# Two-layer cross-attention network with a top-2 low-rank expert feed-forward block

A Trainium2 kernel in Tile, and a series of changes to it. Each change is traced through the code, then its result is given.

The kernel splits the 2048 rows of x into eight half-blocks of 256 rows, and runs each through layer-0 attention, an MLP, an expert feed-forward block and layer 1. Each phase is a Python generator, and `weave` interleaves the generators by rank, by estimated times and by the prerequisites listed in `streams`; this interleaving fixes the traced order. Operands of most matmuls are split into a high and a low part, so that three matmuls approximate one fp32 product in PSUM; ScalarE and VectorE evacuate PSUM, and together with GpSimd they split and normalise. SBUF work tiles rotate through a few slots per tag (`SLOTS`), and PSUM gives two banks to each of the tags "t", "m", "e" and "acc". Tile derives the semaphores from the tile accesses, and the prerequisites bound how many tiles of a tag are live together.

## The inputs

The reference program's inputs, by name, type and shape:

~~~text
x: float32 [2, 1024, 256]
ctx_768: float32 [2, 64, 192]
L0_xattn_Wq: float32 [256, 256]
L0_xattn_bq: float32 [256]
L0_xattn_Wk: float32 [192, 256]
L0_xattn_bk: float32 [256]
L0_xattn_Wv: float32 [192, 256]
L0_xattn_bv: float32 [256]
L0_xattn_W1: float32 [256, 512]
L0_xattn_b1: float32 [512]
L0_xattn_W2: float32 [512, 256]
L0_xattn_b2: float32 [256]
L0_ffn_wi: float32 [1024, 256]
L0_ffn_bi: float32 [1024]
L0_ffn_wo: float32 [256, 1024]
L0_ffn_bo: float32 [256]
L0_ffn_lora_A: float32 [8, 16, 256]
L0_ffn_lora_B: float32 [8, 1024, 16]
L0_ffn_gate_w: float32 [8, 256]
L0_ffn_gate_b: float32 [8]
L1_xattn_Wq: float32 [256, 256]
L1_xattn_bq: float32 [256]
L1_xattn_Wk: float32 [192, 256]
L1_xattn_bk: float32 [256]
L1_xattn_Wv: float32 [192, 256]
L1_xattn_bv: float32 [256]
L1_ffn_weight: float32 [256, 256]
L1_ffn_disha: float32 [64, 256]
~~~

## The kernel

This version passes the check below.

~~~python
from contextlib import ExitStack
import concourse.bass as bass
import concourse.tile as tile
from concourse import mybir
from concourse._compat import with_exitstack
F32 = mybir.dt.float32
F32R = mybir.dt.float32r
F16 = mybir.dt.float16
BF16 = mybir.dt.bfloat16
AF = mybir.ActivationFunctionType
ALU = mybir.AluOpType
AX = mybir.AxisListType
P = 128
D = 256
DC = D // P
TD = 192
M = 64
H = 16
DH = D // H
NP = H // 2
VW = 2 * DH + 2
NE = 8
R = 16
GU = NE + NE * R
FF = 1024
FC = FF // P
F1 = 512 // P
NT = 4
TB = NT * P
TH = TB // 2
EPS = 1e-5
F32_MIN = 2.0**-126
KS = (P, TD - P)
PK = 3 * 32
PKS = PK + 4
SHIFT = 40.0
@with_exitstack
def xattn_ffn_kernel(ctx: ExitStack, tc: tile.TileContext, a: dict, out):
    nc = tc.nc
    B = 2
    NB = 4
    BLK_PER_B = NB // B
    x_r = a["x"].rearrange("b s d -> (b s) d").rearrange("(n p t) d -> n p t d", n=NB, t=NT)
    out_r = out.rearrange("b s d -> (b s) d").rearrange("(n p t) d -> n p t d", n=NB, t=NT)
    const = ctx.enter_context(tc.tile_pool(name="const", bufs=1))
    xp = ctx.enter_context(tc.tile_pool(name="xp", bufs=1))
    small = ctx.enter_context(tc.tile_pool(name="small", bufs=2))
    work = ctx.enter_context(tc.tile_pool(name="work", bufs=1))
    psum = ctx.enter_context(tc.tile_pool(name="psum", bufs=1, space=bass.MemoryType.PSUM))
    def c_tile(shape, name, dt=F32):
        return const.tile(shape, dt, tag=name, name=name)
    SLOTS = {"ax": 6, "ex": 4, "u": 4, "qp": 2, "e16": 6, "mh": 8, "eh": 4, "t2": 3, "d": 2, "xn": 3, "gu": 2, "o": 2, "cx": 2}
    BANKS = {"t": 2, "m": 2, "e": 2, "acc": 2}
    def w_tile(shape, tag, name, dt=F32):
        return work.tile(shape, dt, tag=tag, name=name, bufs=SLOTS[tag])
    def s_tile(shape, tag, dt=F32):
        return small.tile(shape, dt, tag=tag, name=tag)
    def g_tile(shape, tag, dt=F32):
        return small.tile(shape, dt, tag=tag, name=tag, bufs=1)
    def p_tile(tag, shape=None, dt=F32):
        return psum.tile(shape or [P, 512], dt, tag=tag, name=tag, bufs=BANKS[tag])
    v, s, g = nc.vector, nc.scalar, nc.gpsimd
    xs = {}
    def half_of(ap, hb):
        return ap[hb // 2][:, hb % 2 * 2 : hb % 2 * 2 + 2]
    XB = 7
    def load_x(hb):
        xs[hb] = xp.tile([P, 2, D], F32, tag="x", name=f"x{hb}", bufs=XB)
        nc.sync.dma_start(out=xs[hb], in_=half_of(x_r, hb))
    def load_c(name, shape, eng=None):
        t = c_tile(shape, name)
        (eng or nc.sync).dma_start(out=t, in_=a[name])
        return t
    def load_bcast(name, n, eng=None):
        t = c_tile([P, n], name)
        (eng or nc.gpsimd).dma_start(out=t, in_=a[name].partition_broadcast(P))
        return t
    def alloc_split(name, cols):
        return c_tile([P, cols], name + "_h", F32R), c_tile([P, cols], name + "_l", F32R)
    def load_split(name, parts, eng):
        hi, lo = parts
        cols = hi.shape[1]
        for k in range(0, cols, 512):
            e = min(cols, k + 512)
            raw = w_tile([P, 512], "t2", "raw")[:, 0 : e - k]
            nc.sync.dma_start(out=raw, in_=a[name][:, k:e])
            if eng == "v":
                v.tensor_copy(hi[:, k:e], raw)
            else:
                s.copy(hi[:, k:e], raw)
            g.tensor_tensor(lo[:, k:e], raw, hi[:, k:e].bitcast(F32), ALU.subtract)
            yield 0, 700
    def lo_of(dst, src, hi):
        v.tensor_tensor(dst, src, hi.bitcast(F32), ALU.subtract)
    def mm3(pm, A, Bm, start=True, stop=True):
        (ah, al), (bh, bl) = A, Bm
        nc.tensor.matmul(pm, lhsT=ah, rhs=bh, start=start, stop=False)
        nc.tensor.matmul(pm, lhsT=ah, rhs=bl, start=False, stop=False)
        nc.tensor.matmul(pm, lhsT=al, rhs=bh, start=False, stop=stop)
    def cut(parts, lo, hi):
        return tuple(y[:, lo:hi] for y in parts)
    def normalise(xt):
        stats = s_tile([P, 2, 6], "stats")
        mv = s_tile([P, 2, 2], "mv")
        for t in range(2):
            v.bn_stats(stats[:, t, :], xt[:, t, :])
            v.bn_aggr(mv[:, t, :], stats[:, t, :])
        rstd = s_tile([P, 2], "rstd")
        g.tensor_scalar(rstd, mv[:, :, 1], EPS, None, ALU.add)
        g.tensor_tensor(rstd, rstd, mhalf, ALU.pow)
        xn = w_tile([P, 2, D], "xn", "xn")
        for t in range(2):
            v.tensor_scalar(
                xn[:, t], xt[:, t, :], mv[:, t, 0:1], rstd[:, t : t + 1], ALU.subtract, ALU.mult
            )
        return xn
    def transposed(src, hi, lo):
        pt = p_tile("t", [P, 2, DC, P])
        for t in range(2):
            for c in range(DC):
                nc.tensor.transpose(pt[:, t, c], src[:, t, c * P : (c + 1) * P], ident)
        s.copy(hi, pt)
        lo_of(lo, pt, hi)
    def t_tiles(tag):
        r = [w_tile([P, DC, 2, P], tag, "xT", F32R) for _ in range(2)]
        return r, [x.rearrange("p c t q -> p t c q") for x in r]
    def key_proj(ctxd, wk, bk, dst):
        for hc in range(DC):
            pm = p_tile("m")
            for c, k in enumerate(KS):
                nc.tensor.matmul(
                    pm[:, 0:P].rearrange("p (b m) -> p b m", b=B),
                    lhsT=wk[0:k, c, hc * P : (hc + 1) * P],
                    rhs=ctxd[0:k, c, :].rearrange("p (b j m) -> p b j m", b=B, j=2)[:, :, 0, :],
                    start=(c == 0), stop=(c == 1),
                )
            s.activation(dst[:, hc], pm[:, 0:P], AF.Identity, bias=bk[:, hc : hc + 1])
    def setup0():
        ctxw = w_tile([P, 2, 2 * P + 2 * D], "qp", "ctxw")
        nc.scalar.dma_start(out=ctxw, in_=a["ctxw"])
        ctxd, awk, awv = (
            ctxw[:, :, 0 : 2 * P], ctxw[:, :, 2 * P : 2 * P + D], ctxw[:, :, 2 * P + D :]
        )
        shrow = w_tile([P, 2 * M], "t2", "shrow")
        nc.scalar.dma_start(out=shrow[PK:PKS], in_=a["shrow"])
        v.tensor_copy(
            kp[PK:PKS].rearrange("q c p b j m -> q (c p b) (j m)"),
            shrow[PK:PKS].unsqueeze(1).to_broadcast([4, 4 * DC * B, 2 * M]),
        )
        kd = w_tile([P, DC, B, 2, M], "cx", "kd")
        g.memset(kd, 0.0)
        akT = w_tile([P, DC, P], "cx", "akT")
        key_proj(ctxd, awk, abk, akT)
        yield 3000, 1000
        for j in range(2):
            r = slice(j * M, (j + 1) * M)
            v.tensor_copy(kd[r, :, :, j, :], akT[r].rearrange("p c (b m) -> p c b m", b=B))
        kdh = w_tile([P, DC, B, 2, M], "t2", "kdh", F16)
        kdl = w_tile([P, DC, B, 2, M], "t2", "kdl", F16)
        v.tensor_copy(kdh, kd)
        v.tensor_tensor(kdl, kd, kdh, ALU.subtract)
        for c in range(DC):
            for t, src in enumerate((kdh, kdh, kdl)):
                nc.sync.dma_start(
                    out=kp[t * 32 : t * 32 + 32, c].rearrange("q p b j m -> q p (b j m)"),
                    in_=src[:, c].rearrange("q b j m -> q (b j m)"),
                )
        yield 0, 3000
        abv_bc = w_tile([P, D], "gu", "abv_bc")
        nc.gpsimd.dma_start(out=abv_bc, in_=a["abv"].partition_broadcast(P))
        for b in range(B):
            vblk = w_tile([P, NP, VW], "t2", "vblk")
            g.memset(vblk, 0.0)
            for j in range(2):
                g.memset(vblk[j * M : (j + 1) * M, :, 2 * DH + j : 2 * DH + j + 1], 1.0)
            pm = p_tile("m")
            for c, k in enumerate(KS):
                nc.tensor.matmul(
                    pm[:, 0:D], lhsT=ctxd[0:k, c, b * P : (b + 1) * P], rhs=awv[0:k, c, :],
                    start=(c == 0), stop=(c == 1),
                )
            pv = pm[:, 0:D].rearrange("q (p j d) -> q p j d", j=2, d=DH)
            bv = abv_bc.rearrange("q (p j d) -> q p j d", j=2, d=DH)
            for j in range(2):
                r = slice(j * M, (j + 1) * M)
                v.tensor_tensor(
                    vblk[r, :, j * DH : (j + 1) * DH], pv[r, :, j, :], bv[r, :, j, :], ALU.add
                )
            for i in range(3):
                v.tensor_copy(v3[i][:, b], vblk)
                if i < 2:
                    v.tensor_tensor(vblk, vblk, v3[i][:, b], ALU.subtract)
        yield 3000, 0
    os, qs = {}, {}
    def att_q(n):
        xt = xs[n]
        xn = normalise(xt)
        yield 0, 3500
        g.tensor_tensor(xt, xt, ab2_bc.unsqueeze(1).to_broadcast([P, 2, D]), ALU.add)
        xT, xT_tc = t_tiles("ax")
        transposed(xn, *xT_tc)
        yield 436, 1500
        qT = [w_tile([P, DC, TH], "ax", "qT", F16) for _ in range(2)]
        for hc in range(DC):
            pm = p_tile("m")[:, 0:TH]
            for c in range(DC):
                mm3(
                    pm, cut(awq, c * D + hc * P, c * D + hc * P + P),
                    tuple(x[:, c].rearrange("p t q -> p (t q)") for x in xT), c == 0, c == DC - 1,
                )
            s.activation(qT[0][:, hc], pm, AF.Identity, bias=abq[:, hc : hc + 1])
            v.scalar_tensor_tensor(
                qT[1][:, hc], pm, abq[:, hc : hc + 1], qT[0][:, hc], ALU.add, ALU.subtract
            )
            yield 654, 0
        qp = w_tile([P, 4, DC, TH], "qp", "qp", F16)
        for t, i in enumerate((0, 1, 0)):
            nc.sync.dma_start(
                out=qp[t * 32 : t * 32 + 32].rearrange("q p c t -> q p (c t)"),
                in_=qT[i].rearrange("q c t -> q (c t)"),
            )
        qs[n] = qp
        yield 0, 4000
    def att(n):
        b, qp = n // 2 // BLK_PER_B, qs.pop(n)
        mx = s_tile([P, DC, 2, 2, 4], "mx")
        for c in range(DC):
            for t in range(2):
                pm = p_tile("m")
                for pp in range(4):
                    nc.tensor.matmul(
                        pm[:, pp * P : pp * P + P],
                        lhsT=qp[0:PK, pp, c, t * P : (t + 1) * P],
                        rhs=kp[0:PK, c, pp, b].rearrange("q j m -> q (j m)"),
                        start=True, stop=True,
                    )
                v.tensor_reduce(
                    mx[:, c, t].rearrange("q j p -> q p j"),
                    pm.rearrange("q (p j m) -> q p j m", j=2, m=M), AX.X, ALU.max,
                )
                yield 428, 300
        mx = mx.rearrange("q c t j p -> q (c t) (j p)")
        ms = s_tile([P, 2 * DC, 2, 8], "ms", F16)
        v.tensor_scalar(ms[:, :, 0], mx, -SHIFT, None, ALU.add)
        v.scalar_tensor_tensor(
            ms[:, :, 1], mx, -SHIFT, ms[:, :, 0], ALU.add, ALU.subtract
        )
        yield 0, 800
        pt = p_tile("t", [P, 2 * DC, P], F16)
        for i in range(2 * DC):
            nc.tensor.transpose(
                pt[0:16, i, :], ms[:, i].rearrange("q i h -> q (i h)"), ident16
            )
        mT = w_tile([16, TB], "t2", "mT", F16)
        s.copy(mT, pt[0:16].rearrange("p t q -> p (t q)"))
        nc.sync.dma_start(
            out=qp[PK:PKS].rearrange("q p c t -> q p (c t)"), in_=mT
        )
        yield 436, 3000
        o = w_tile([P, 2, D], "o", "o")
        for c in range(DC):
            ee = []
            for p2 in range(2):
                pm = p_tile("m")
                for i in range(2):
                    pp = p2 * 2 + i
                    nc.tensor.matmul(
                        pm[:, i * TH : i * TH + TH],
                        lhsT=kp[0:PKS, c, pp, b].rearrange("q j m -> q (j m)"),
                        rhs=qp[0:PKS, pp, c], start=True, stop=True,
                    )
                e = w_tile([P, TB], "t2", "e32")
                e1 = w_tile([P, TB], "e16", "e1", F16)
                e2 = w_tile([P, TB], "e16", "e2", F16)
                s.activation(e, pm, AF.Exp, scale=1.0 / DH**0.5)
                s.activation(e1, pm, AF.Exp, scale=1.0 / DH**0.5)
                v.tensor_tensor(e2, e, e1, ALU.subtract)
                ee += [(e1[:, i * TH : i * TH + TH], e2[:, i * TH : i * TH + TH]) for i in range(2)]
                yield 216, 800
            yield 0, 500
            pm = p_tile("m")
            for t in range(2):
                av = pm[:, t * 4 * VW : (t + 1) * 4 * VW].rearrange("p (h w) -> p h w", w=VW)
                cols = slice(t * P, (t + 1) * P)
                for pp, (e1, e2) in enumerate(ee):
                    terms = [(e1, 0), (e1, 1), (e1, 2), (e2, 0), (e2, 1)]
                    for i, (y, k) in enumerate(terms):
                        nc.tensor.matmul(
                            av[:, pp, :], lhsT=y[:, cols], rhs=v3[k][:, b, c * 4 + pp, :],
                            start=(i == 0), stop=(i == len(terms) - 1),
                        )
                rec = s_tile([P, 4, 2], "rec")
                v.reciprocal(rec, av[:, :, 2 * DH : VW])
                v.tensor_tensor(
                    o[:, t, c * P : (c + 1) * P].rearrange("q (p j d) -> q p j d", j=2, d=DH),
                    av[:, :, 0 : 2 * DH].rearrange("q p (j d) -> q p j d", j=2),
                    rec.unsqueeze(3).to_broadcast([P, 4, 2, DH]),
                    ALU.mult,
                )
            yield 1120, 0
        os[n] = o
        yield 0, 600
    def mlp(n):
        o, xt = os.pop(n), xs[n]
        oT, oT_tc = t_tiles("ax")
        transposed(o, *oT_tc)
        yield 436, 1500
        h1 = []
        for fc in range(F1):
            pm = p_tile("m")[:, 0:TH]
            for c in range(DC):
                mm3(
                    pm, cut(aw1, c * 512 + fc * P, c * 512 + fc * P + P),
                    tuple(x[:, c].rearrange("p t q -> p (t q)") for x in oT), c == 0, c == DC - 1,
                )
            h = w_tile([P, TH], "t2", "hr")
            hh = w_tile([P, TH], "mh", "h1h", F32R)
            hl = w_tile([P, TH], "mh", "h1l", F32R)
            s.activation(h, pm, AF.Relu, bias=ab1[:, fc : fc + 1])
            v.tensor_copy(hh, h)
            g.tensor_tensor(hl, h, hh.bitcast(F32), ALU.subtract)
            h1.append((hh, hl))
            yield 654, 0
        yield 0, 1200
        pm = p_tile("m", [P, 2, D])
        for t in range(2):
            for fc in range(F1):
                mm3(
                    pm[:, t], cut(h1[fc], t * P, t * P + P), cut(aw2, fc * D, fc * D + D),
                    fc == 0, fc == F1 - 1,
                )
        v.tensor_tensor(xt, pm, xt, ALU.add)
        yield 2616, 700
    ex, tails = {}, {}
    def exp_norm(n):
        k, half = n // 2, n % 2
        if half == 0:
            ex[k] = (
                [w_tile([P, DC, TB], "ex", "exT", F32R) for _ in range(2)],
                s_tile([P, NT, NE], "logits"), w_tile([P, NT, NE * R], "gu", "gu"),
            )
        xT, logits, gu = ex[k]
        xn = normalise(xs[n])
        yield 0, 3500
        hs = slice(half * TH, half * TH + TH)
        transposed(xn, *(x[:, :, hs].rearrange("p c (t q) -> p t c q", t=2) for x in xT))
        yield 436, 1500
        pm = p_tile("m")
        pg = pm[:, 0 : 2 * GU].rearrange("p (t n) -> p t n", n=GU)
        for t in range(2):
            q = half * TH + t * P
            for c in range(DC):
                mm3(
                    pg[:, t], tuple(x[:, c, q : q + P] for x in xT), cut(gu_w, c * GU, c * GU + GU),
                    c == 0, c == DC - 1,
                )
        ts = slice(half * 2, half * 2 + 2)
        v.tensor_tensor(
            logits[:, ts], pg[:, :, 0:NE], gb_bc.unsqueeze(1).to_broadcast([P, 2, NE]), ALU.add
        )
        s.copy(gu[:, ts], pg[:, :, NE:GU])
        yield 1300, 600
    def exp_head(n):
        xT, logits, gu = ex[n]
        sc = g_tile([P, NT, NE], "sc")
        def b_e(x):
            return x.unsqueeze(2).to_broadcast([P, NT, NE])
        m0, ssum, rs = (g_tile([P, NT], k) for k in ("m0", "ssum", "rs"))
        v.tensor_reduce(m0, logits, AX.X, ALU.max)
        v.tensor_tensor(sc, logits, b_e(m0), ALU.subtract)
        s.activation(sc, sc, AF.Exp)
        yield 0, 600
        v.tensor_reduce(ssum, sc, AX.X, ALU.add)
        v.reciprocal(rs, ssum)
        v.tensor_tensor(sc, sc, b_e(rs), ALU.mult)
        v.scalar_tensor_tensor(sc, sc, F32_MIN, sc, ALU.is_ge, ALU.mult)
        def pick(x, name):
            m, mw = (g_tile([P, NT], k + name) for k in ("m", "mw"))
            eq, pk = (g_tile([P, NT, NE], k + name) for k in ("eq", "pk"))
            v.tensor_reduce(m, x, AX.X, ALU.max)
            v.tensor_tensor(eq, x, b_e(m), ALU.is_equal)
            v.tensor_tensor(eq, eq, first, ALU.mult)
            v.tensor_reduce(mw, eq, AX.X, ALU.max)
            v.tensor_tensor(pk, eq, b_e(mw), ALU.is_equal)
            return pk
        k1 = pick(sc, "1")
        yield 0, 500
        s2 = g_tile([P, NT, NE], "s2")
        v.scalar_tensor_tensor(s2, k1, -2.0, sc, ALU.mult, ALU.add)
        k2 = pick(s2, "2")
        kd2 = g_tile([P, NT, NE], "kd2")
        v.tensor_tensor(kd2, k2, k1, ALU.subtract)
        ks = g_tile([P, NT, NE], "ks")
        vs = s_tile([P, NT], "vs")
        v.tensor_tensor(ks, k1, k2, ALU.add)
        v.tensor_tensor(ks, ks, sc, ALU.mult)
        v.tensor_reduce(vs, ks, AX.X, ALU.add)
        us = [w_tile([P, NT, NE * R], "gu", "u"), gu]
        for u, kk in zip(us, (k1, kd2)):
            g.tensor_tensor(
                *(y.rearrange("p t (e r) -> p t e r", r=R) for y in (u, gu)),
                kk.unsqueeze(3).to_broadcast([P, NT, NE, R]), ALU.mult,
            )
        ex[n] = xT, us, vs
        yield 0, 2500
    def exp_u(n):
        xT, us, vs = ex[n]
        uT = []
        for u in us:
            pt = p_tile("t")
            for t in range(NT):
                nc.tensor.transpose(pt[:, t * P : t * P + P], u[:, t], ident)
            uh = w_tile([P, TB], "u", "uTh", F32R)
            ul = w_tile([P, TB], "u", "uTl", F32R)
            s.copy(uh, pt)
            lo_of(ul, pt, uh)
            uT.append((uh, ul))
            yield 436, 500
        ex[n] = xT, uT, vs
    def exp_dense(n, halves=(0, 1)):
        xT, uT, vs = ex[n]
        q0, q1 = halves[0] * TH, halves[-1] * TH + TH
        W = q1 - q0
        pe = W / 512 * 216
        acc = [p_tile("acc", [P, 2, D]) for _ in halves]
        hs = {}
        def up(fc):
            f = fc * P
            pb = p_tile("e")[:, 0:W]
            mm3(pb, cut(lb, f, f + P), cut(uT[1], q0, q1))
            d = w_tile([P, TB], "d", "d")[:, 0:W]
            s.copy(d, pb)
            yield 3 * pe, 0
            pa = p_tile("e")[:, 0:W]
            for c in range(DC):
                mm3(
                    pa, cut(wi, c * FF + f, c * FF + f + P), tuple(x[:, c, q0:q1] for x in xT),
                    c == 0, False,
                )
            mm3(pa, cut(lb, f, f + P), cut(uT[0], q0, q1), False, True)
            r1 = w_tile([P, TB], "t2", "r1")[:, 0:W]
            s.activation(r1, pa, AF.Relu, bias=bi[:, fc : fc + 1])
            v.scalar_tensor_tensor(d, pa, bi[:, fc : fc + 1], d, ALU.add, ALU.add)
            v.scalar_tensor_tensor(r1, d, 0.0, r1, ALU.max, ALU.add)
            hh = w_tile([P, TB], "eh", "h2h", F32R)[:, 0:W]
            hl = w_tile([P, TB], "eh", "h2l", F32R)[:, 0:W]
            s.copy(hh, r1)
            g.tensor_tensor(hl, r1, hh.bitcast(F32), ALU.subtract)
            hs[fc] = hh, hl
            yield 9 * pe, 0
        def down(fc):
            hh, hl = hs.pop(fc)
            for t in range(2 * len(halves)):
                cols = slice(t * P, t * P + P)
                pm = acc[t // 2][:, t % 2, :]
                for i, (x, w) in enumerate(((hh, wo[0]), (hh, wo[1]), (hl, wo[0]))):
                    nc.tensor.matmul(
                        pm, lhsT=x[:, cols], rhs=w[:, fc * D : fc * D + D],
                        start=(fc == 0 and i == 0 and t % 2 == 0), stop=(fc == FC - 1 and i == 2),
                        skip_group_check=True,
                    )
                if t % 2:
                    yield 654, 0
        LAG = 1
        for fc in range(FC):
            yield from up(fc)
            if fc == 1:
                for h in halves:
                    for t in range(2):
                        xt, gt = xs[2 * n + h][:, t, :], vs[:, h * 2 + t : h * 2 + t + 1]
                        v.scalar_tensor_tensor(xt, bo_bc, gt, xt, ALU.mult, ALU.add)
            if fc >= LAG:
                yield from down(fc - LAG)
        def tail():
            for fc in range(FC - LAG, FC):
                yield from down(fc)
            for i, h in enumerate(halves):
                for t in range(2):
                    xt, gt = xs[2 * n + h][:, t, :], vs[:, h * 2 + t : h * 2 + t + 1]
                    v.scalar_tensor_tensor(xt, acc[i][:, t, :], gt, xt, ALU.mult, ALU.add)
            yield 0, 500
        tails[n, halves] = tail()
    def exp_tail(n, halves=(0, 1)):
        yield from tails.pop((n, halves))
    L1 = {}
    def setup1():
        gkh, gkl = alloc_split("gk", DC * P)
        cvh, cvl = alloc_split("cv", B * D)
        gh, gl = alloc_split("gT", DC * D)
        bqk = c_tile([P, P], "bqk")
        cwk, cwv, cwqT = (w_tile([P, 2, D], "ex", f"cw{i}") for i in range(3))
        for i, w in enumerate((cwk, cwv, cwqT)):
            nc.sync.dma_start(
                out=w, in_=a["cw"][:, i * 2 * D : (i + 1) * 2 * D].rearrange("p (c n) -> p c n", c=2)
            )
        ctxd = w_tile([P, 2, 2 * P], "u", "ctxd")
        nc.sync.dma_start(out=ctxd, in_=a["ctxw"][:, :, 0 : 2 * P])
        yield 0, 3000
        ckT = w_tile([P, DC, P], "u", "ckT")
        key_proj(ctxd, cwk, cbk, ckT)
        yield 900, 1000
        gk = w_tile([P, DC * P], "eh", "gk_raw")
        for dc in range(DC):
            pm = p_tile("m")
            for hc in range(DC):
                nc.tensor.matmul(
                    pm[:, 0:P], lhsT=cwqT[:, hc, dc * P : dc * P + P], rhs=ckT[:, hc],
                    start=(hc == 0), stop=(hc == DC - 1),
                )
            s.copy(gk[:, dc * P : dc * P + P], pm[:, 0:P])
        yield 900, 1000
        v.tensor_copy(gkh, gk)
        lo_of(gkl, gk, gkh)
        bq_bc = w_tile([P, DC, P], "eh", "bq_bc")
        for hc in range(DC):
            v.tensor_copy(bq_bc[:, hc], cbq[:, hc : hc + 1].to_broadcast([P, P]))
        pm = p_tile("m")
        for hc in range(DC):
            nc.tensor.matmul(
                pm[:, 0:P], lhsT=bq_bc[:, hc], rhs=ckT[:, hc], start=(hc == 0), stop=(hc == DC - 1)
            )
        s.copy(bqk, pm[:, 0:P])
        yield 500, 500
        cv = w_tile([P, B * D], "u", "cv_raw")
        cbv2 = w_tile([P, D], "cx", "cbv2")
        nc.gpsimd.dma_start(out=cbv2, in_=a["cbv"].partition_broadcast(P))
        for b in range(B):
            pm = p_tile("m")
            for c, k in enumerate(KS):
                nc.tensor.matmul(
                    pm[:, 0:D], lhsT=ctxd[0:k, c, b * P : (b + 1) * P], rhs=cwv[0:k, c, :],
                    start=(c == 0), stop=(c == 1),
                )
            v.tensor_tensor(cv[:, b * D : b * D + D], pm[:, 0:D], cbv2, ALU.add)
        v.tensor_copy(cvh, cv)
        lo_of(cvl, cv, cvh)
        yield 1700, 1000
        gT = w_tile([P, DC, D], "eh", "gT")
        dis = w_tile([P, D], "u", "dis")
        nc.sync.dma_start(out=gT, in_=a["gw"])
        nc.sync.dma_start(out=dis, in_=a["dis"])
        gT2 = w_tile([P, DC * D], "eh", "gT2")
        g.tensor_tensor(
            gT2.rearrange("p (c d) -> p c d", c=DC), gT,
            dis.unsqueeze(1).to_broadcast([P, DC, D]), ALU.add,
        )
        s.copy(gh, gT2)
        g.tensor_tensor(gl, gT2, gh.bitcast(F32), ALU.subtract)
        L1.update(gk=(gkh, gkl), bqk=bqk, cv=(cvh, cvl), g=(gh, gl))
        yield 0, 1000
    def layer1(n):
        xt, b = xs[n], n // 2 // BLK_PER_B
        xn = normalise(xt)
        yield 0, 3500
        xh, xl = (w_tile([P, 2, DC, P], "cx", "cxT", F32R) for _ in range(2))
        transposed(xn, xh, xl)
        yield 436, 1500
        pm = p_tile("m")
        sc = pm[:, 0 : 2 * M].rearrange("p (t m) -> p t m", m=M)
        for t in range(2):
            for c in range(DC):
                k = c * P + b * M
                mm3(sc[:, t, :], (xh[:, t, c], xl[:, t, c]), cut(L1["gk"], k, k + M), c == 0, c == DC - 1)
        bm = slice(b * M, b * M + M)
        e = g_tile([P, 2, M], "e1")
        v.tensor_tensor(e, sc, L1["bqk"][:, bm].unsqueeze(1).to_broadcast([P, 2, M]), ALU.add)
        mx, ssum, rec = (s_tile([P, 2], k) for k in ("mx1", "ssum1", "rec1"))
        v.tensor_reduce(mx, e, AX.X, ALU.max)
        v.tensor_tensor(e, e, mx.unsqueeze(2).to_broadcast([P, 2, M]), ALU.subtract)
        s.activation(e, e, AF.Exp)
        v.tensor_reduce(ssum, e, AX.X, ALU.add)
        v.reciprocal(rec, ssum)
        yield 1300, 1500
        pt = p_tile("t")
        for t in range(2):
            nc.tensor.transpose(pt[0:M, t * P : t * P + P], e[:, t, :], ident)
        eT = g_tile([P, 2 * P], "eT1", F32R)
        s.copy(eT[0:M], pt[0:M, 0 : 2 * P])
        lo_of(eT[M:P], pt[0:M, 0 : 2 * P], eT[0:M])
        yield 218, 800
        pm = p_tile("m")
        for t in range(2):
            lhs = eT[:, t * P : t * P + P]
            po = pm[:, t * D : t * D + D]
            for i in range(2):
                nc.tensor.matmul(
                    po, lhsT=lhs, rhs=L1["cv"][i][:, b * D : b * D + D], start=(i == 0), stop=(i == 1)
                )
            v.scalar_tensor_tensor(
                xt[:, t, :], po, rec[:, t : t + 1], xt[:, t, :], ALU.mult, ALU.add
            )
        yield 436, 500
        xn = normalise(xt)
        yield 0, 3500
        xh, xl = (w_tile([P, 2, DC, P], "cx", "cxT", F32R) for _ in range(2))
        transposed(xn, xh, xl)
        yield 436, 1500
        pm = p_tile("m")
        for t in range(2):
            po = pm[:, t * D : t * D + D]
            for c in range(DC):
                mm3(po, (xh[:, t, c], xl[:, t, c]), cut(L1["g"], c * D, c * D + D), c == 0, c == DC - 1)
        v.tensor_tensor(xt, pm.rearrange("p (t d) -> p t d", t=2), xt, ALU.add)
        nc.sync.dma_start(out=half_of(out_r, n), in_=xt)
        if n + XB < 2 * NB:
            load_x(n + XB)
        yield 1300, 0
    def weave(streams):
        now, ready, done = 0, {k: 0 for k in streams}, {}
        while streams:
            can = {
                k: max([ready[k]] + [done[d] for d in before])
                for k, (_, before, _) in streams.items() if all(d in done for d in before)
            }
            now = max(now, min(can.values()))
            k = min((k for k in can if can[k] <= now), key=lambda k: (streams[k][0], can[k]))
            try:
                pe, wait = next(streams[k][2])
                now += pe
                ready[k] = now + wait
            except StopIteration:
                done[k] = ready[k]
                del streams[k]
    load_x(0)
    ident = load_c("ident", [P, P], nc.scalar)
    load_x(1)
    ident16 = c_tile([P, P], "ident16", F16)
    v.tensor_copy(ident16, ident)
    bcol = load_c("bcol", [P, 20], nc.scalar)
    abk, abq, ab1, cbk, cbq, bi = (
        bcol[:, i:j] for i, j in ((0, 2), (2, 4), (4, 8), (8, 10), (10, 12), (12, 20))
    )
    mhalf = c_tile([P, 2], "mhalf")
    g.memset(mhalf, -0.5)
    kp = c_tile([P, DC, 4, B, 2, M], "kp", F16)
    v3 = [c_tile([P, B, NP, VW], f"v3_{i}", BF16) for i in range(3)]
    awq, aw1, aw2 = alloc_split("awq", DC * D), alloc_split("aw1", DC * 512), alloc_split("aw2", F1 * D)
    gu_w, wi, lb, wo = (
        alloc_split("guw", DC * GU), alloc_split("wi", DC * FF), alloc_split("lb", FF),
        alloc_split("wo", FC * D),
    )
    def setup_first():
        yield from load_split("awq", awq, "v")
        yield 0, 100
    def setup_mlp():
        load_x(2)
        load_x(3)
        yield from load_split("aw1", aw1, "s")
        yield from load_split("aw2", aw2, "s")
        yield 0, 100
    def setup_exp():
        yield from load_split("guw", gu_w, "s")
        for n in range(4, XB):
            load_x(n)
        yield from load_split("lb", lb, "s")
        yield from load_split("wi", wi, "s")
        yield from load_split("wo", wo, "s")
        g.tensor_tensor(bo_bc, bo_bc, bo_bc, ALU.add)
        yield 0, 100
    ab2_bc = load_bcast("ab2", D)
    gb_bc = load_bcast("gb", NE)
    bo_bc = load_bcast("bo", D)
    first = load_c("first", [P, NT, NE], nc.scalar)
    streams = {
        "setup0": (0, (), setup0()),
        "awq": (1, (), setup_first()),
        "aw": (2, ("awq",), setup_mlp()),
        "ew": (3, ("aw",), setup_exp()),
        "setup1": (1, ("setup0",), setup1()),
    }
    def stream(name, n, rank, gen, same=(), earlier=()):
        before = tuple(k if k in streams else f"{k}{n}" for k in same)
        before += tuple(f"{k}{n - d}" for k, d in earlier if n >= d)
        streams[f"{name}{n}"] = (rank + n, before, gen)
    for n in range(2 * NB):
        k, h = n // 2, n % 2
        stream("q", n, 50, att_q(n), ("awq", "setup0"), (("q", 1), ("att", 2)))
        if n >= XB:
            r, bef, gen = streams[f"q{n}"]
            streams[f"q{n}"] = r, bef + (f"one{n - XB}",), gen
        stream("att", n, 40, att(n), ("q", "setup0"), (("att", 1), ("mlp", 2)))
        stream("mlp", n, 20, mlp(n), ("att", "aw"), (("mlp", 1),))
        stream("norm", n, 10, exp_norm(n), ("mlp", "ew", "setup1"), (("norm", 1),))
        if h == 0 and k >= 1:
            r, b, gen = streams[f"norm{n}"]
            streams[f"norm{n}"] = r, b + (f"head{k - 1}",) + ((f"dense{k - 2}",) if k > 1 else ()), gen
    for n in range(NB):
        streams[f"head{n}"] = (10 + n, (f"norm{2 * n + 1}",), exp_head(n))
        stream("u", n, 10, exp_u(n), ("head",), (("dense", 1),))
        if n < NB - 1:
            stream("dense", n, 100, exp_dense(n), ("u",), (("tail", 1),))
            stream("tail", n, 60, exp_tail(n), ("dense",))
        else:
            stream("densea", n, 100, exp_dense(n, (0,)), ("u",), (("tail", 1),))
            stream("taila", n, 60, exp_tail(n, (0,)), ("densea",))
            stream("dense", n, 100, exp_dense(n, (1,)), ("taila",))
            stream("tail", n, 60, exp_tail(n, (1,)), ("dense",))
    for n in range(2 * NB):
        d = f"tail{n // 2}" if n != 2 * NB - 2 else f"taila{NB - 1}"
        stream("one", n, 30, layer1(n), (d, "setup1"), (("one", 1),))
    weave(streams)
def _rows(w, np):
    k, n = w.shape
    return np.ascontiguousarray(w.reshape(k // P, P, n).transpose(1, 0, 2).reshape(P, -1))
def _layout(i, np):
    def ctx_rows(w):
        return _rows(np.concatenate([w, np.zeros((2 * P - TD, w.shape[1]), w.dtype)]), np).reshape(P, 2, -1)
    ctx = i["ctx_768"]
    cT = ctx.transpose(2, 0, 1)
    ctxd = np.stack([cT, cT], axis=2).reshape(TD, -1)
    col = lambda x: x.reshape(-1, P).T
    f32 = np.float32
    def pair(w):
        return w.reshape(-1, DC, 4, 32).swapaxes(2, 3).reshape(w.shape)
    r = {"x": i["x"]}
    r["ctxw"] = np.concatenate(
        [ctx_rows(ctxd), ctx_rows(pair(i["L0_xattn_Wk"])), ctx_rows(i["L0_xattn_Wv"])], axis=2
    )
    r["bcol"] = np.concatenate(
        [col(pair(i["L0_xattn_" + k])) for k in ("bk", "bq")] + [col(i["L0_xattn_b1"])]
        + [col(i["L1_xattn_" + k]) for k in ("bk", "bq")] + [col(i["L0_ffn_bi"])], axis=1
    )
    r["abv"], r["ab2"], r["gb"], r["bo"], r["cbv"] = (
        i[k] for k in ("L0_xattn_bv", "L0_xattn_b2", "L0_ffn_gate_b", "L0_ffn_bo", "L1_xattn_bv")
    )
    r["awq"] = _rows(pair(i["L0_xattn_Wq"]), np)
    r["aw1"] = _rows(i["L0_xattn_W1"], np)
    r["aw2"] = _rows(i["L0_xattn_W2"], np)
    la = i["L0_ffn_lora_A"].reshape(NE * R, D)
    r["guw"] = _rows(np.concatenate([i["L0_ffn_gate_w"].T, la.T], axis=1), np)
    r["wi"] = _rows(i["L0_ffn_wi"].T, np)
    r["lb"] = i["L0_ffn_lora_B"].transpose(0, 2, 1).reshape(NE * R, FF)
    r["wo"] = _rows(i["L0_ffn_wo"].T, np)
    r["cw"] = np.concatenate(
        [ctx_rows(i["L1_xattn_Wk"]).reshape(P, -1), ctx_rows(i["L1_xattn_Wv"]).reshape(P, -1),
         _rows(i["L1_xattn_Wq"].T, np)], axis=1
    )
    r["gw"] = _rows(i["L1_ffn_weight"].T, np).reshape(P, DC, D)
    r["dis"] = np.concatenate([i["L1_ffn_disha"]] * 2)
    r["ident"] = np.eye(P, dtype=f32)
    sh = np.zeros((4, 2, M), f32)
    for k in range(4):
        sh[k, k % 2] = -1.0
    r["shrow"] = sh.reshape(4, 2 * M)
    r["first"] = np.broadcast_to(np.arange(NE, 0, -1, dtype=f32), (P, NT, NE))
    return r
_OUT = ((2, 1024, 256), "float32")
def kernel(**inputs):
    import numpy as _np
    import concourse.bacc as _bacc
    import concourse.tile as _tile
    from concourse import mybir as _mybir
    from concourse.bass_utils import run_bass_kernel_spmd as _run
    nc = _bacc.Bacc("TRN2", target_bir_lowering=False, num_devices=1)
    arrays, args = {}, {}
    for name, x in _layout({k: _np.asarray(w) for k, w in inputs.items()}, _np).items():
        x = _np.ascontiguousarray(x)
        arrays[f"in_{name}_dram"] = x
        args[name] = nc.dram_tensor(
            f"in_{name}_dram", x.shape, _mybir.dt.from_np(x.dtype), kind="ExternalInput"
        ).ap()
    shape, dtype = _OUT
    out = nc.dram_tensor("out_0_dram", shape, _mybir.dt.from_np(_np.dtype(dtype)), kind="ExternalOutput").ap()
    with _tile.TileContext(nc, schedule_with_timeline_sim=True) as tc:
        xattn_ffn_kernel(tc, args, out)
    r = _run(nc, [arrays], core_ids=[0])
    return r.results[0]["out_0_dram"]
~~~

## The check

Each version is built for the chip and then run in the instruction-level simulator with its race detector on. The run must end, and the outputs must be finite and agree with the reference within bounds. A version can fail by a data race (a PSUM bank conflict among them), a semaphore race, a deadlock, NaN or inf, wrong values, a read of memory that it has not written, or a refusal by the build. The simulator fills memory that was never written with NaN and refuses most reads of bytes that still belong to an earlier tile. Tile gives a tile its slot at its first write; tiles of one tag take their slots in the order in which the code first writes them, while other ready work may be reordered; a deadlock over slots is found when the kernel is built.

## Change 1, to the kernel above

~~~diff
--- before.py
+++ after.py
@@ -155,15 +155,15 @@
         for j in range(2):
             r = slice(j * M, (j + 1) * M)
             v.tensor_copy(kd[r, :, :, j, :], akT[r].rearrange("p c (b m) -> p c b m", b=B))
-        kdh = w_tile([P, DC, B, 2, M], "t2", "kdh", F16)
-        kdl = w_tile([P, DC, B, 2, M], "t2", "kdl", F16)
+        kdh = w_tile([P, DC, B, 2, M], "t2", "kdh", F32R)
+        kdl = w_tile([P, DC, B, 2, M], "t2", "kdl", F32R)
         v.tensor_copy(kdh, kd)
-        v.tensor_tensor(kdl, kd, kdh, ALU.subtract)
+        v.tensor_tensor(kdl, kd, kdh.bitcast(F32), ALU.subtract)
         for c in range(DC):
             for t, src in enumerate((kdh, kdh, kdl)):
                 nc.sync.dma_start(
-                    out=kp[t * 32 : t * 32 + 32, c].rearrange("q p b j m -> q p (b j m)"),
-                    in_=src[:, c].rearrange("q b j m -> q (b j m)"),
+                    out=kp[t * 32 : t * 32 + 32, c].bitcast(F32).rearrange("q p b j m -> q p (b j m)"),
+                    in_=src[:, c].bitcast(F32).rearrange("q b j m -> q (b j m)"),
                 )
         yield 0, 3000
         abv_bc = w_tile([P, D], "gu", "abv_bc")
@@ -200,7 +200,7 @@
         xT, xT_tc = t_tiles("ax")
         transposed(xn, *xT_tc)
         yield 436, 1500
-        qT = [w_tile([P, DC, TH], "ax", "qT", F16) for _ in range(2)]
+        qT = [w_tile([P, DC, TH], "ax", "qT", F32R) for _ in range(2)]
         for hc in range(DC):
             pm = p_tile("m")[:, 0:TH]
             for c in range(DC):
@@ -210,14 +210,14 @@
                 )
             s.activation(qT[0][:, hc], pm, AF.Identity, bias=abq[:, hc : hc + 1])
             v.scalar_tensor_tensor(
-                qT[1][:, hc], pm, abq[:, hc : hc + 1], qT[0][:, hc], ALU.add, ALU.subtract
+                qT[1][:, hc], pm, abq[:, hc : hc + 1], qT[0][:, hc].bitcast(F32), ALU.add, ALU.subtract
             )
             yield 654, 0
-        qp = w_tile([P, 4, DC, TH], "qp", "qp", F16)
+        qp = w_tile([P, 4, DC, TH], "qp", "qp", F32R)
         for t, i in enumerate((0, 1, 0)):
             nc.sync.dma_start(
-                out=qp[t * 32 : t * 32 + 32].rearrange("q p c t -> q p (c t)"),
-                in_=qT[i].rearrange("q c t -> q (c t)"),
+                out=qp[t * 32 : t * 32 + 32].bitcast(F32).rearrange("q p c t -> q p (c t)"),
+                in_=qT[i].bitcast(F32).rearrange("q c t -> q (c t)"),
             )
         qs[n] = qp
         yield 0, 4000
@@ -240,21 +240,21 @@
                 )
                 yield 428, 300
         mx = mx.rearrange("q c t j p -> q (c t) (j p)")
-        ms = s_tile([P, 2 * DC, 2, 8], "ms", F16)
+        ms = s_tile([P, 2 * DC, 2, 8], "ms", F32R)
         v.tensor_scalar(ms[:, :, 0], mx, -SHIFT, None, ALU.add)
         v.scalar_tensor_tensor(
-            ms[:, :, 1], mx, -SHIFT, ms[:, :, 0], ALU.add, ALU.subtract
+            ms[:, :, 1], mx, -SHIFT, ms[:, :, 0].bitcast(F32), ALU.add, ALU.subtract
         )
         yield 0, 800
-        pt = p_tile("t", [P, 2 * DC, P], F16)
+        pt = p_tile("t", [P, 2 * DC, P])
         for i in range(2 * DC):
             nc.tensor.transpose(
-                pt[0:16, i, :], ms[:, i].rearrange("q i h -> q (i h)"), ident16
-            )
-        mT = w_tile([16, TB], "t2", "mT", F16)
+                pt[0:16, i, :], ms[:, i].bitcast(F32).rearrange("q i h -> q (i h)"), ident
+            )
+        mT = w_tile([16, TB], "t2", "mT", F32R)
         s.copy(mT, pt[0:16].rearrange("p t q -> p (t q)"))
         nc.sync.dma_start(
-            out=qp[PK:PKS].rearrange("q p c t -> q p (c t)"), in_=mT
+            out=qp[PK:PKS].bitcast(F32).rearrange("q p c t -> q p (c t)"), in_=mT.bitcast(F32)
         )
         yield 436, 3000
         o = w_tile([P, 2, D], "o", "o")
@@ -624,15 +624,13 @@
     load_x(0)
     ident = load_c("ident", [P, P], nc.scalar)
     load_x(1)
-    ident16 = c_tile([P, P], "ident16", F16)
-    v.tensor_copy(ident16, ident)
     bcol = load_c("bcol", [P, 20], nc.scalar)
     abk, abq, ab1, cbk, cbq, bi = (
         bcol[:, i:j] for i, j in ((0, 2), (2, 4), (4, 8), (8, 10), (10, 12), (12, 20))
     )
     mhalf = c_tile([P, 2], "mhalf")
     g.memset(mhalf, -0.5)
-    kp = c_tile([P, DC, 4, B, 2, M], "kp", F16)
+    kp = c_tile([P, DC, 4, B, 2, M], "kp", F32R)
     v3 = [c_tile([P, B, NP, VW], f"v3_{i}", BF16) for i in range(3)]
     awq, aw1, aw2 = alloc_split("awq", DC * D), alloc_split("aw1", DC * 512), alloc_split("aw2", F1 * D)
     gu_w, wi, lb, wo = (
@@ -761,7 +759,7 @@
         ).ap()
     shape, dtype = _OUT
     out = nc.dram_tensor("out_0_dram", shape, _mybir.dt.from_np(_np.dtype(dtype)), kind="ExternalOutput").ap()
-    with _tile.TileContext(nc, schedule_with_timeline_sim=True) as tc:
+    with _tile.TileContext(nc, linearize=True) as tc:
         xattn_ffn_kernel(tc, args, out)
     r = _run(nc, [arrays], core_ids=[0])
     return r.results[0]["out_0_dram"]
~~~

The change moves the layer-0 score path (kdh, kdl, qT, qp, kp, ms, mT) from F16 to F32R, drops ident16 and builds with linearize=True instead of schedule_with_timeline_sim=True. Two things are to be checked: whether every DMA, subtract, transpose and matmul on these tiles sees operand dtypes that agree, and whether the enlarged kp and qp fit in SBUF with slots freed in linearized order.

`kdh`, `kdl`, `qT` and `mT`, and their targets `kp` and `qp`, are F32R. All three `nc.sync.dma_start` sites put `.bitcast(F32)` on `out` and `in_`, so F32 meets F32 and nothing is cast. The subtracts read `kdh`, `qT[0][:, hc]` and `ms[:, :, 0]` bitcast to F32. The transposes take `ms` as F32 with the F32 `ident` into an F32 `pt` of 4 x 128 x 4 = 2048 bytes, one bank. Both score matmuls pair F32R `kp` with F32R `qp`. The dtypes agree.

Padded to 32 bytes, `const` takes 88672 bytes per partition, `xp` 14336, `small` 4384 and `work` 104448, with two "qp" slots of 8192. The sum 211840 is below the 208 KiB (212992) in the Trainium skill's "SBUF — State Buffer".

In traced order, `q` n lists `att` n-2, the last reader of the "qp" slot it reuses. "t2" tiles live within one step, two at once against three slots. "ax" serves four tiles of `att_q` and two of `mlp`. "o" is bounded by the `mlp` n-2 that `att` lists, "ex" and "u" by the `dense` streams that `norm` and `u` list, and "gu" by `u`, which comes before the next block's `norm` in rank. `load_x(n + XB)` follows the store of the tile it replaces.

Verdict: it passes the check.

Result: the version passed the check.

## Change 2, to the kernel above

~~~diff
--- before.py
+++ after.py
@@ -632,7 +632,7 @@
     )
     mhalf = c_tile([P, 2], "mhalf")
     g.memset(mhalf, -0.5)
-    kp = c_tile([P, DC, 4, B, 2, M], "kp", F16)
+    kp = c_tile([P, DC, 4, B, 2, M], "kp", F32R)
     v3 = [c_tile([P, B, NP, VW], f"v3_{i}", BF16) for i in range(3)]
     awq, aw1, aw2 = alloc_split("awq", DC * D), alloc_split("aw1", DC * 512), alloc_split("aw2", F1 * D)
     gu_w, wi, lb, wo = (
~~~

The change declares the constant tile kp as F32R instead of F16 and leaves kdh, kdl, qp and every access to kp as they are. Two things are to be checked: whether the score matmuls in att may take kp as lhsT beside qp as rhs, and whether the nc.sync DMAs from kdh and kdl into kp join dtypes that their queue accepts.

`att` reads `kp` in two matmuls: first as `rhs` with `lhsT=qp[0:PK, pp, c, t * P : (t + 1) * P]`, then as `lhsT` with `rhs=qp[0:PKS, pp, c]`. `qp` is still F16, so both now join a four-byte F32R operand with a two-byte one, a mismatch that the diff creates. Every `att` stream lists "setup0" among its prerequisites, so these matmuls are traced only after `setup0` has ended, and the writes of `kp` are met before them.

In `setup0` the first write of `kp` is `v.tensor_copy` from `shrow`, and VectorE converts F32 on the way. The next step makes `kdh` and `kdl` as F16 tiles and copies them with `nc.sync.dma_start` into `kp[t * 32 : t * 32 + 32, c]`, now F32R, with no bitcast. At `c` = 0, `t` = 0 the source is F16 `kdh`, so the DMA must cast. The Trainium skill's "DMA: Bandwidth & Descriptors" reserves casts for DMAs from GpSimd, and `nc.sync` is not one. The build refuses this transfer.

Verdict: the build refuses it.

Result: the version was refused by the build.

~~~text
ValueError: only gpsimd can initiate dmas that cast (dtypes that differ, or float32r to float32r), but attempted to cast in_=AP(tensor=Tile(name='kdh_138', shape=VecI64([128, 2, 2, 2, 64]), dtype=dt.float16, base_partition=0, manual_sbuf_range=None, manual_base_name=None, donated_from=None), offset=0, ap=[[512, 128], [1, 256]], const_val=None, runtime_checks=(), dep_tracking_offset=None) to out=AP(tensor=Tile(name='kp_82', shape=VecI64([128, 2, 4, 2, 2, 64]), dtype=dt.float32r, base_partition=0, manual_sbuf_range=None, manual_base_name=None, donated_from=None), offset=0, ap=[[2048, 32], [256, 4], [1, 256]], const_val=None, runtime_checks=(), dep_tracking_offset=None)
  line 765, in kernel: xattn_ffn_kernel(tc, args, out)
  line 701, in xattn_ffn_kernel: weave(streams)
  line 618, in weave: pe, wait = next(streams[k][2])
[cut]
~~~

## Change 3, on top of change 1

This one passes the check and is taken as given; a later change starts from it.

~~~diff
--- before.py
+++ after.py
@@ -57,8 +57,8 @@
         return small.tile(shape, dt, tag=tag, name=tag)
     def g_tile(shape, tag, dt=F32):
         return small.tile(shape, dt, tag=tag, name=tag, bufs=1)
-    def p_tile(tag, shape=None, dt=F32):
-        return psum.tile(shape or [P, 512], dt, tag=tag, name=tag, bufs=BANKS[tag])
+    def p_tile(tag, shape=None):
+        return psum.tile(shape or [P, 512], F32, tag=tag, name=tag, bufs=BANKS[tag])
     v, s, g = nc.vector, nc.scalar, nc.gpsimd
     xs = {}
     def half_of(ap, hb):
~~~

## Change 4, to the kernel above

~~~diff
--- before.py
+++ after.py
@@ -521,8 +521,8 @@
             )
         s.copy(bqk, pm[:, 0:P])
         yield 500, 500
-        cv = w_tile([P, B * D], "u", "cv_raw")
-        cbv2 = w_tile([P, D], "cx", "cbv2")
+        cv = w_tile([P, B * D], "t2", "cv_raw")
+        cbv2 = w_tile([P, D], "t2", "cbv2")
         nc.gpsimd.dma_start(out=cbv2, in_=a["cbv"].partition_broadcast(P))
         for b in range(B):
             pm = p_tile("m")
@@ -535,11 +535,11 @@
         v.tensor_copy(cvh, cv)
         lo_of(cvl, cv, cvh)
         yield 1700, 1000
-        gT = w_tile([P, DC, D], "eh", "gT")
-        dis = w_tile([P, D], "u", "dis")
+        gT = w_tile([P, DC, D], "t2", "gT")
+        dis = w_tile([P, D], "t2", "dis")
         nc.sync.dma_start(out=gT, in_=a["gw"])
         nc.sync.dma_start(out=dis, in_=a["dis"])
-        gT2 = w_tile([P, DC * D], "eh", "gT2")
+        gT2 = w_tile([P, DC * D], "t2", "gT2")
         g.tensor_tensor(
             gT2.rearrange("p (c d) -> p c d", c=DC), gT,
             dis.unsqueeze(1).to_broadcast([P, DC, D]), ALU.add,
~~~

In setup1 the staging tiles cv, cbv2, gT, dis and gT2 move from tags "u", "cx" and "eh" to tag "t2", which has three slots. Two things are to be checked: whether gT, dis and gT2 can be live together beside the other streams' "t2" tiles, and whether cv and cbv2 release their slots without depending on a later "t2" tile.

`gT` and `dis` are filled by two DMAs, `gT2` is written from both, and `gh` and `gl` are made from `gT2`, all before the next `yield`. The three are therefore consecutive "t2" tiles in code order, and at the write of `gT2` all three slots are needed. An earlier holder, whether `cv`, `cbv2`, or a `raw`, `mT`, `e32` or `hr` of another stream, has its last reader inside its own step, traced before `gT`. That reader does not use `gT2`, so the third slot comes free. A later "t2" tile waits for the readers of `gT`, `dis` or `gT2`, which ask for no further "t2" slot.

`cbv2` is written by its DMA and read by two `v.tensor_tensor` adds into `cv`. `cv` is then read by `v.tensor_copy(cvh, cv)` and `lo_of(cvl, cv, cvh)`, which write constants. The adds also need `pm`, made from `ctxd` and `cwv` under tags "u" and "ex". Two slots serve the pair, and both are given back with no later "t2" tile. The largest staging tile is 2048 bytes, the existing slot size.

Verdict: it passes the check.

Result: the version passed the check.

## Change 5, on top of change 3

~~~diff
--- before.py
+++ after.py
@@ -147,9 +147,9 @@
             kp[PK:PKS].rearrange("q c p b j m -> q (c p b) (j m)"),
             shrow[PK:PKS].unsqueeze(1).to_broadcast([4, 4 * DC * B, 2 * M]),
         )
-        kd = w_tile([P, DC, B, 2, M], "cx", "kd")
+        kd = w_tile([P, DC, B, 2, M], "xn", "kd")
         g.memset(kd, 0.0)
-        akT = w_tile([P, DC, P], "cx", "akT")
+        akT = w_tile([P, DC, P], "xn", "akT")
         key_proj(ctxd, awk, abk, akT)
         yield 3000, 1000
         for j in range(2):
@@ -166,7 +166,7 @@
                     in_=src[:, c].bitcast(F32).rearrange("q b j m -> q (b j m)"),
                 )
         yield 0, 3000
-        abv_bc = w_tile([P, D], "gu", "abv_bc")
+        abv_bc = w_tile([P, D], "xn", "abv_bc")
         nc.gpsimd.dma_start(out=abv_bc, in_=a["abv"].partition_broadcast(P))
         for b in range(B):
             vblk = w_tile([P, NP, VW], "t2", "vblk")
@@ -362,10 +362,10 @@
         yield 1300, 600
     def exp_head(n):
         xT, logits, gu = ex[n]
-        sc = g_tile([P, NT, NE], "sc")
+        sc = s_tile([P, NT, NE], "sc")
         def b_e(x):
             return x.unsqueeze(2).to_broadcast([P, NT, NE])
-        m0, ssum, rs = (g_tile([P, NT], k) for k in ("m0", "ssum", "rs"))
+        m0, ssum, rs = (s_tile([P, NT], k) for k in ("m0", "ssum", "rs"))
         v.tensor_reduce(m0, logits, AX.X, ALU.max)
         v.tensor_tensor(sc, logits, b_e(m0), ALU.subtract)
         s.activation(sc, sc, AF.Exp)
~~~

In setup0 kd, akT and abv_bc move to tag "xn", and in exp_head sc, m0, ssum and rs come from s_tile with two buffers instead of g_tile with one. Two things are to be checked: whether the three "xn" slots serve setup0 and normalise with every holder able to release, and whether the second buffers in the small pool still fit in SBUF.

`kd` has 512 x 4 = 2048 bytes and `akT` and `abv_bc` have 1024, so the "xn" slot stays at 2048. These three tiles are the whole use of the tag in `setup0`, one slot each. `akT` is last read by the copies into `kd`, `kd` by the subtract into `kdl`, and `abv_bc` by the adds into `vblk`. `normalise` runs in "q", which lists "setup0", and in "norm" and "one", which list "setup1", itself behind "setup0"; so all three slots are free when it begins. Each `xn` is finished by the transposes of its stream's next step. The `("q", 1)`, `("norm", 1)` and `("one", 1)` prerequisites keep one stream of each kind active, so at most three `xn` tiles are live in linearized order.

The second buffers add 128 bytes for `sc` and 32 each, padded, for `m0`, `ssum` and `rs`: 224 bytes per partition. Const 88672, x 14336, small 4384 + 224 and work 104448 sum to 212064 bytes. About 212,800 bytes are usable, so about 700 bytes remain.

Verdict: it passes the check.

Result: the version passed the check.
